# Moving the last tiles' fp4 rounding from Pool to the Vector engine, and packing the last tile's gate and up quarters two to a slot

A Trainium2 kernel in raw Bass, reviewed for correctness before it was run.

## The reference

~~~python
import numpy as np
import jax
import jax.numpy as jnp
def _softmax(x, axis=-1):
    return jax.nn.softmax(x, axis=axis)
def _gelu(x):
    return jax.nn.gelu(x, approximate=True)
def _silu(x):
    return jax.nn.silu(x)
def _sigmoid(x):
    return jax.nn.sigmoid(x)
def _layernorm(x, axis=-1, eps=1e-05):
    m = jnp.mean(x, axis=axis, keepdims=True)
    v = jnp.var(x, axis=axis, keepdims=True)
    return (x - m) / jnp.sqrt(v + eps)
def _scatter_add(tgt, idx, src, axis=0):
    return tgt.at[idx].add(src)
def _segment_sum(src, seg, n):
    return jax.ops.segment_sum(src, seg, n)
kernel_name = 'mk_xattn_ffn_d1_seqx_r4_f7fc60'
def setup_inputs(seed: int=0):
    np.random.seed(seed)
    _w = jnp.asarray
    def _rec_inputs():
        import jax
        import jax.numpy as jnp
        _rk = jax.random.key(seed)
        x = -0.0003929 + 0.9999 * jax.random.normal(jax.random.fold_in(_rk, 1), (4, 1024, 256), jnp.float32)
        _lenS = 1024 - jax.random.randint(jax.random.fold_in(_rk, 7), (4,), 0, max(1, 1024 // 4) + 1, jnp.int32)
        _lenS2 = 154 - jax.random.randint(jax.random.fold_in(_rk, 8), (4,), 0, max(1, 154 // 4) + 1, jnp.int32)
        _ctx_768P = jax.random.normal(jax.random.fold_in(_rk, 11), (4, 16, 192), jnp.float32)
        _ctx_768c = jax.random.dirichlet(jax.random.fold_in(_rk, 511), 0.3 * jnp.ones((16,), jnp.float32), (4, 154))
        _ctx_768t = jnp.einsum('bsk,bkd->bsd', _ctx_768c, _ctx_768P)
        _ctx_768t = _ctx_768t * jax.lax.rsqrt(jnp.mean(jnp.square(_ctx_768t)) + 1e-12) * 0.953939
        ctx_768 = -0.00055796 + 0.999787 * (_ctx_768t + 0.3 * jax.random.normal(jax.random.fold_in(_rk, 611), (4, 154, 192), jnp.float32))
        return (x, ctx_768)
    x, ctx_768 = _rec_inputs()
    def _L0_xattn_setup():
        import jax, jax.numpy as jnp
        import numpy as np
        HEADS = 16
        DIM_HEAD = 64
        SCALE = DIM_HEAD ** (-0.5)
        key = jax.random.key(seed)
        ks = jax.random.split(key, 6)
        B, N, C = (4, 1024, 256)
        M, Cc = (128, 192)
        inner = HEADS * DIM_HEAD
        s = lambda d: d ** (-0.5)
        return {'x': jax.random.normal(ks[0], (B, N, C), jnp.float32), 'context': jax.random.normal(ks[1], (B, M, Cc), jnp.float32), 'Wq': jax.random.normal(ks[2], (C, inner), jnp.float32) * s(C), 'Wk': jax.random.normal(ks[3], (Cc, inner), jnp.float32) * s(Cc), 'Wv': jax.random.normal(ks[4], (Cc, inner), jnp.float32) * s(Cc), 'Wo': jax.random.normal(ks[5], (inner, C), jnp.float32) * s(inner), 'bo': jnp.zeros((C,), jnp.float32)}
    _L0_xattn_all = _L0_xattn_setup()
    _L0_xattn_in = {k: v for k, v in _L0_xattn_all.items() if k in ('Wq', 'Wk', 'Wv', 'Wo', 'bo')}
    del _L0_xattn_all
    def _L0_ffn_setup():
        import jax, jax.numpy as jnp
        import numpy as np
        BLOCK = 16
        _GRID = jnp.array([0.0, 0.5, 1.0, 1.5, 2.0, 3.0, 4.0, 6.0], dtype=jnp.float32)
        _MID = jnp.array([0.25, 0.75, 1.25, 1.75, 2.5, 3.5, 5.0], dtype=jnp.float32)
        def fp4_quant_dequant(x):
            shape = x.shape
            xb = x.reshape(shape[:-1] + (shape[-1] // BLOCK, BLOCK))
            scale = jnp.max(jnp.abs(xb), axis=-1, keepdims=True) / 6.0
            scale = jnp.maximum(scale, jnp.float32(1e-12))
            xn = xb / scale
            idx = jnp.searchsorted(_MID, jnp.abs(xn))
            q = _GRID[idx] * jnp.sign(xn) * scale
            return q.reshape(shape)
        def fp4_linear(x, w):
            xq = fp4_quant_dequant(x)
            wq = fp4_quant_dequant(w)
            return jnp.einsum('bsk,nk->bsn', xq, wq)
        key = jax.random.key(seed)
        k1, k2, k3, k4 = jax.random.split(key, 4)
        H, I = (256, 704)
        x = jax.random.normal(k1, (4, 1024, H), dtype=jnp.float32)
        w_gate = jax.random.normal(k2, (I, H), dtype=jnp.float32) * 0.02
        w_up = jax.random.normal(k3, (I, H), dtype=jnp.float32) * 0.02
        w_down = jax.random.normal(k4, (H, I), dtype=jnp.float32) * 0.02
        return {'x': x, 'w_gate': w_gate, 'w_up': w_up, 'w_down': w_down}
    _L0_ffn_all = _L0_ffn_setup()
    _L0_ffn_in = {k: v for k, v in _L0_ffn_all.items() if k in ('w_gate', 'w_up', 'w_down')}
    del _L0_ffn_all
    return {'x': x, 'ctx_768': ctx_768, 'L0_xattn_Wq': _L0_xattn_in['Wq'], 'L0_xattn_Wk': _L0_xattn_in['Wk'], 'L0_xattn_Wv': _L0_xattn_in['Wv'], 'L0_xattn_Wo': _L0_xattn_in['Wo'], 'L0_xattn_bo': _L0_xattn_in['bo'], 'L0_ffn_w_gate': _L0_ffn_in['w_gate'], 'L0_ffn_w_up': _L0_ffn_in['w_up'], 'L0_ffn_w_down': _L0_ffn_in['w_down']}
def reference(x, ctx_768, L0_xattn_Wq, L0_xattn_Wk, L0_xattn_Wv, L0_xattn_Wo, L0_xattn_bo, L0_ffn_w_gate, L0_ffn_w_up, L0_ffn_w_down):
    import jax
    import jax.numpy as jnp
    def _L0_xattn_ref(x, context, Wq, Wk, Wv, Wo, bo):
        import jax, jax.numpy as jnp
        import numpy as np
        HEADS = 16
        DIM_HEAD = 64
        SCALE = DIM_HEAD ** (-0.5)
        B, N, _ = x.shape
        M = context.shape[1]
        q = (x @ Wq).reshape(B, N, HEADS, DIM_HEAD).transpose(0, 2, 1, 3)
        k = (context @ Wk).reshape(B, M, HEADS, DIM_HEAD).transpose(0, 2, 1, 3)
        v = (context @ Wv).reshape(B, M, HEADS, DIM_HEAD).transpose(0, 2, 1, 3)
        dots = jnp.einsum('bhnd,bhmd->bhnm', q, k) * SCALE
        attn = jax.nn.softmax(dots, axis=-1)
        out = jnp.einsum('bhnm,bhmd->bhnd', attn, v)
        out = out.transpose(0, 2, 1, 3).reshape(B, N, HEADS * DIM_HEAD)
        return out @ Wo + bo
    def _L0_ffn_ref(x, w_gate, w_up, w_down):
        import jax, jax.numpy as jnp
        import numpy as np
        BLOCK = 16
        _GRID = jnp.array([0.0, 0.5, 1.0, 1.5, 2.0, 3.0, 4.0, 6.0], dtype=jnp.float32)
        _MID = jnp.array([0.25, 0.75, 1.25, 1.75, 2.5, 3.5, 5.0], dtype=jnp.float32)
        def fp4_quant_dequant(x):
            shape = x.shape
            xb = x.reshape(shape[:-1] + (shape[-1] // BLOCK, BLOCK))
            scale = jnp.max(jnp.abs(xb), axis=-1, keepdims=True) / 6.0
            scale = jnp.maximum(scale, jnp.float32(1e-12))
            xn = xb / scale
            idx = jnp.searchsorted(_MID, jnp.abs(xn))
            q = _GRID[idx] * jnp.sign(xn) * scale
            return q.reshape(shape)
        def fp4_linear(x, w):
            xq = fp4_quant_dequant(x)
            wq = fp4_quant_dequant(w)
            return jnp.einsum('bsk,nk->bsn', xq, wq)
        gate = fp4_linear(x, w_gate)
        y = fp4_linear(x, w_up)
        h = jax.nn.silu(gate) * y
        return fp4_linear(h, w_down)
    x = x + _L0_xattn_ref(_layernorm(x, axis=-1), ctx_768, L0_xattn_Wq, L0_xattn_Wk, L0_xattn_Wv, L0_xattn_Wo, L0_xattn_bo)
    x = x + _L0_ffn_ref(_layernorm(x, axis=-1), L0_ffn_w_gate, L0_ffn_w_up, L0_ffn_w_down)
    return x
_drawn_inputs = setup_inputs
def setup_inputs(seed=0):
    import zlib
    import numpy as np
    out = dict(_drawn_inputs(seed))
    spreads = {'L0_xattn_bo': (0.0, 0.1)}
    factors = {}
    for name, (base, spread) in spreads.items():
        noise = np.random.default_rng([zlib.crc32(name.encode()), seed]).standard_normal(out[name].shape)
        drawn = base * np.exp(spread * noise) if base else spread * noise
        out[name] = jnp.asarray(drawn.astype(out[name].dtype))
    for name, factor in factors.items():
        out[name] = (out[name] * factor).astype(out[name].dtype)
    return out
~~~

## The kernel before

This version passed the check below.

Parts that the change does not touch are left out, as marked.

~~~python
from contextlib import ExitStack
import concourse.bass as bass
from concourse import mybir
ALU = mybir.AluOpType
ACT = mybir.ActivationFunctionType
AX_X = mybir.AxisListType.X
F32 = mybir.dt.float32
F32R = mybir.dt.float32r
U32 = mybir.dt.uint32
P = 128
BLOCK = 16
EPS = 1e-5
EXPONENT = 0x7F800000
STEP = 1.5 * 2.0**22
TIES_DOWN = 1.0 - 2.0**-22
LEAST_SCALE = 1e-12
def xattn_ffn_kernel(nc: bass.Bass, x, ctx_768, Wq, Wk, Wv, Wo, bo, w_gate, w_up, w_down, out):
    NB, N, C = x.shape
    _, M, CC = ctx_768.shape
    INNER = Wq.shape[1]
    F = w_gate.shape[0]
    D = 64
    H = INNER // D
    SCALE = float(D) ** -0.5
    KT = C // P
    PAIRS = H // 2
    GROUPS = H // 4
    TILES = NB * N // P
    TPB = N // P
    PPB = TPB // 2
    SLOTS = PAIRS
    REM = 32
    MP = P + REM
    UM = 2 * M
    FT = -(-F // P)
    FP = FT * P
    Q = 4
    QF = F // Q
    QB = QF // BLOCK
    CTX_T = -(-NB * M // P)
# ... lines 41 to 45 left out
    with ExitStack() as stack:
        def sb(name, shape, dt=F32):
            return stack.enter_context(nc.sbuf_tensor(name, shape, dt))
        def sem(name):
            return stack.enter_context(nc.semaphore(name))
# ... lines 51 to 57 left out
        WGU = sb("WGU", [P, KT, 2, 2, F], F32R)
        WD = sb("WD", [P, FT, 2 * C], F32R)
        K_sb = [sb(f"K_{n}", [P, PAIRS, UM], F32R) for n in ("hi", "lo")]
        VT = sb("VT", [P, PAIRS, 2 * MP])
# ... lines 62 to 92 left out
        RAW_IN = [0, 1, 2, 0, 1, 0, 1, 0]
        raw = [eh[:, :], y_xn[:, :], x1_both[:, :, :].rearrange("p i n -> p (i n)")]
        raw_c, raw_s = [hc, hn], [hsc[:, :], gu[:, 0, 0:F // BLOCK]]
        def bank(name):
            return stack.enter_context(nc.psum_tensor(name, [P, 512], F32))
# ... lines 98 to 100 left out
        BANKS = {"q": ps_q, "0": ps_g[0], "1": ps_g[1]}
        FIRST_K = "0101"
        def ctx_bank(r):
            return (ps_s[0], ps_s[1], ps_t, ps_g[0], ps_o)[r]
        ld_ctx, ld_w, ld_wkv, ld_wo, ld_wq, ld_bo = (
            sem(n) for n in ("ld_ctx", "ld_w", "ld_wkv", "ld_wo", "ld_wq", "ld_bo"))
        ld_raw = [sem("ld_raw0"), sem("ld_raw1"), sem("ld_raw2")]
        ld_xa = [sem("ld_xa0"), sem("ld_xa1")]
        ld_xr = [sem("ld_xr0"), sem("ld_xr1")]
        st_y = [sem("st_y0"), sem("st_y1")]
        pad_p, cpad_v, ident_p, pow_p = sem("pad_p"), sem("cpad_v"), sem("ident_p"), sem("pow_p")
        pre_mm, pre_ev, wq_hi, wq_lo, ppad_v = (sem(n) for n in ("pre_mm", "pre_ev", "wq_hi", "wq_lo", "ppad_v"))
        raw_v, raw_p, raw_mm, raw_hi, raw_lo = (sem(n) for n in ("raw_v", "raw_p", "raw_mm", "raw_hi", "raw_lo"))
        k_mm, k_hi, k_lo, v_mm, v_ev = (sem(n) for n in ("k_mm", "k_hi", "k_lo", "v_mm", "v_ev"))
        b_mm, b_hi, b_lo = sem("b_mm"), sem("b_hi"), sem("b_lo")
        ln1_v, ln1_p, xln1_a = sem("ln1_v"), sem("ln1_p"), sem("xln1_a")
        xT_mm, xT_hi, xT_lo = sem("xT_mm"), sem("xT_hi"), sem("xT_lo")
        q_mm, q_hi, q_lo = sem("q_mm"), sem("q_hi"), sem("q_lo")
        s_mm, max_v, exp_a, rsum_v, norm_p = (sem(n) for n in ("s_mm", "max_v", "exp_a", "rsum_v", "norm_p"))
        t_mm, pT_hi, pT_lo, o_mm = sem("t_mm"), sem("pT_hi"), sem("pT_lo"), sem("o_mm")
        xr_p, x1_v, ln2_v, ln2_p, xln2_a = (sem(n) for n in ("xr_p", "x1_v", "ln2_v", "ln2_p", "xln2_a"))
        xq_v, xq_p, xqT_mm, xqT_hi, xqT_lo = (sem(n) for n in ("xq_v", "xq_p", "xqT_mm", "xqT_hi", "xqT_lo"))
        gu_mm, th_a, silu_v, h_v = (sem(n) for n in ("gu_mm", "th_a", "silu_v", "h_v"))
        hq_v, hq_p, hqT_mm, hqT_hi, hqT_lo = (sem(n) for n in ("hq_v", "hq_p", "hqT_mm", "hqT_hi", "hqT_lo"))
        d_mm, y_a, y_v = sem("d_mm"), sem("y_a"), sem("y_v")
        block = stack.enter_context(nc.Block())
        def some(count):
            return not isinstance(count, int) or count > 0
        def schedule(eng, step):
            step(0, 0, before=False, gate=False, down=False, out_=False, setup=("start", 0))
            step(0, 1, gate=False, down=False, out_=False, setup=("settle", 0))
            step(1, 0, down=False, out_=False)
            step(1, 1, out_=False)
            step(2, 0)
            step(2, 1)
            with eng.Fori(1, NB) as b:
# ... lines 137 to 140 left out
                with eng.Fori(1, PPB - 1) as j:
                    step(b * PPB + j, 0)
                    step(b * PPB + j, 1)
            end = TILES // 2
            step(end - 1, 0, ahead=False)
            step(end - 1, 1, ahead=False, queries=False)
            step(end, 0, own=False)
            step(end, 1, own=False, before=False)
            step(end + 1, 0, own=False, before=False, gate=False)
            step(end + 1, 1, own=False, before=False, gate=False, down=False)
        Q_SLOTS = [{0: 4, 1: 5, 2: 6, 4: 7}, {0: 0, 1: 1, 3: 2, 6: 3}]
        def q_unit(par, k):
            return Q_SLOTS[par].get(k)
        JOBS = {
            "start": {1: [("V", 0, "0"), ("V", 1, "1")], 2: [("A", 0, "0"), ("C", 0, "1")],
                      3: [("D", 0, "q"), ("V", 2, "0"), ("V", 3, "1")], 4: [("A", 1, "0"), ("C", 1, "1")],
                      5: [("A", 2, "0"), ("C", 2, "1"), ("D", 1, "q")], 6: [("A", 3, "0")], 7: [("C", 3, "1")]},
            "v": {0: [("V", 0, "0")], 1: [("V", 1, "1")], 3: [("V", 2, "q")], 5: [("V", 3, "q")]},
            "k": {2: [("K", 0, "q")], 4: [("K", 1, "q")], 7: [("K", 2, "0"), ("A", 0, "1")]},
            "roll": {0: [("C", 0, "0"), ("D", 0, "1")], 1: [("A", 1, "0"), ("K", 3, "1")], 3: [("C", 1, "q")],
                     5: [("A", 2, "q")], 6: [("C", 2, "q"), ("D", 1, "0")], 7: [("A", 3, "q"), ("C", 3, "1")]},
            "settle": {},
        }
        B_ORDER = [("A", 0), ("C", 0), ("D", 0), ("A", 1), ("C", 1), ("A", 2), ("C", 2), ("D", 1), ("A", 3), ("C", 3)]
        B_AT = {job: n for n, job in enumerate(B_ORDER)}
        B_JOBS = len(B_ORDER)
        B_NEED = [1, 3, 4, 5, 6, 8, 9, 10]
        KV = PAIRS // 2
        def jobs_at(setup, k):
            return JOBS[setup[0]].get(k, []) if setup else []
        def jobs_before(setup, k):
            if not setup or k > 0:
                return jobs_at(setup, k - 1)
            kind, b = setup
            if kind == "roll":
                return JOBS["k"][SLOTS - 1]
            if kind == "settle":
                return JOBS["start" if isinstance(b, int) else "roll"].get(SLOTS - 1, [])
            return []
        def job_done(kind, i, b):
# ... lines 181 to 185 left out
        DOWN = C // P
        CHUNKS = DOWN + FT
        RAW_N = [F] * DOWN + [2 * C] * FT
        RAW_AT = [0, 1, 3, 5, 7, 10, 12, 15]
        TURN_AT = [3, 4, 5, 7, 8, 9, 10, 13, 15, 18]
        RAW_T = [0]
        for c in range(CHUNKS):
            RAW_T.append(RAW_T[-1] + (2 if c < DOWN else 1))
        RAW_LD = [16 * (1 if c < DOWN else 2) for c in range(CHUNKS)]
# ... lines 195 to 230 left out
        def _(sp):
# ... lines 232 to 266 left out
            load_w(Wv)
            sp.dma_start(bo_all[:, :], bo.rearrange("(a n) -> a n", a=1).to_broadcast([P, C])).then_inc(ld_bo, 16)
            load_xr(0, bass.ts(0, P))
            load_xr(1, bass.ts(1, P))
# ... lines 271 to 349 left out
        def _(pool):
# ... lines 351 to 356 left out
            for v in (eh, y_xn, hn):
                pool.memset(v[:, F:FP], 0.0).then_inc(pad_p, 1)
            def fp4(v, c, scale, done, before, ready, stages=range(3)):
                b = v.rearrange("p (b k) -> p b k", k=BLOCK)
                for i in stages:
                    if i == 0:
                        pool.wait_ge(*ready)
                        pool.tensor_tensor(v, v, c, ALU.add).then_inc(done, 1)
                    else:
                        pool.wait_ge(done, before + i)
                    if i == 1:
                        pool.tensor_tensor(v, v, c, ALU.subtract).then_inc(done, 1)
                    if i == 2:
                        pool.tensor_tensor(b, b, scale.unsqueeze(2).to_broadcast(list(b.shape)), ALU.mult)\
                            .then_inc(done, 1)
            def rstd(mv, rs, nm, ready, done, before):
                pool.wait_ge(*ready)
                pool.tensor_tensor(rs, rs, mv[:, 1:2], ALU.add).then_inc(done, 1)
                pool.tensor_tensor(nm, mv[:, 0:1], minus, ALU.mult).then_inc(done, 1)
                pool.wait_ge(done, before + 2)
                pool.tensor_tensor(rs, rs, pow_arg, ALU.pow).then_inc(done, 1)
                pool.wait_ge(done, before + 3)
                pool.tensor_tensor(nm, nm, rs, ALU.mult).then_inc(done, 1)
            pool.wait_ge(pow_p, 2)
            for n in range(2):
# ... lines 382 to 385 left out
            def round_chunk(c):
                n = RAW_N[c]
                fp4(raw[RAW_IN[c]][:, 0:n], raw_c[c % 2][:, 0:n], raw_s[c % 2][:, 0:n // BLOCK], raw_p, 3 * c,
                    (raw_v, 6 * c + 6))
            def normalise(t, u):
                pool.wait_ge(rsum_v, PAIRS * t + u + 1)
                unit = probs[:, 2 * u:2 * u + 2, 0:M]
                pool.tensor_tensor(unit, unit, rsum[:, 2 * u:2 * u + 2].unsqueeze(2)
                                   .to_broadcast([P, 2, M]), ALU.mult).then_inc(norm_p, 1)
            def quantise_hidden(n, stages):
                fp4(hn[:, 0:F], hc[:, :], hsc[:, :], hq_p, 3 * n, (hq_v, 9 * n + 9), stages)
            def step(pair, par, own=True, before=True, gate=True, down=True, out_=True, ahead=True, queries=True,
                     setup=None):
                t = 2 * pair + par
                e, f, d = t - 1, t - 2, t - 3
                for k in range(SLOTS):
                    if before and k == 0:
                        normalise(e, PAIRS - 1)
                    if own and k >= 1:
                        normalise(t, k - 1)
                    if raw_at(t, k, 2) is not None:
                        round_chunk(raw_at(t, k, 2))
                    if own and k == 0:
                        pool.wait_ge(ld_xr[par], 16 * (pair + 1))
                        if isinstance(t, int) and t == 0:
                            pool.wait_ge(ld_bo, 16)
                        pool.tensor_tensor(xr[par][:, :], xr[par][:, :], bo_all[:, :], ALU.add).then_inc(xr_p, 1)
                    if down and 1 <= k < 4:
                        quantise_hidden(d, (k - 1,))
                    if own and ahead and k == 3:
                        rstd(mv1, rs1, nm1, (ln1_v, 3 * t + 12), ln1_p, 4 * t + 12)
                    if before and k == 4:
                        rstd(mv2, rs2, nm2, (ln2_v, 3 * e + 3), ln2_p, 4 * e)
                    if before and k == 6:
                        pool.wait_ge(xq_v, 6 * e + 4)
                        xb = xn.rearrange("p (b k) -> p b k", k=BLOCK)
                        pool.tensor_tensor(xb, xb, xri[:, :].unsqueeze(2).to_broadcast(list(xb.shape)), ALU.mult)\
                            .then_inc(xq_p, 1)
                    if before and k == 7:
                        fp4(xn, xc, xsc[:, :], xq_p, 4 * e + 1, (xq_v, 6 * e + 6))
            schedule(pool, step)
        @block.scalar
        def _(act):
            def hi_part(dst, src, ready, done):
                act.wait_ge(*ready)
                act.activation(dst, src, ACT.Copy).then_inc(done, 1)
            def q_hi_part(pair, u):
                hi_part(q_sb[0][:, u, :], ps_q[:, 0:2 * P], (q_mm, PAIRS * pair + u + 1), q_hi)
            def take_hi(job, b):
                kind, i, bank_ = job
                if kind == "V":
                    act.wait_ge(v_mm, KV * b + i + 1)
                    if isinstance(b, int) and i == 0:
                        act.wait_ge(pad_p, 4)
                    for s in range(2):
                        h = slice(D * s, D * s + D)
                        ins = act.activation(VT[h, 2 * i:2 * i + 2, s * MP:s * MP + M],
                                             pair_of(BANKS[bank_], M)[h], ACT.Copy)
                    ins.then_inc(v_ev, 1)
                if kind == "K":
                    act.wait_ge(k_mm, KV * b + i + 1)
                    if isinstance(b, int) and i == 0:
                        act.wait_ge(cpad_v, 4)
                    for s in range(2):
                        h = slice(D * s, D * s + D)
                        ins = act.activation(k_dst(0, i, s), pair_of(BANKS[bank_], M)[h], ACT.Copy)
                    ins.then_inc(k_hi, 1)
# ... lines 453 to 470 left out
            for i in range(KV):
                n = slice(i * 2 * P, (i + 1) * 2 * P)
                if i == 0:
                    act.wait_ge(ld_wq, 16)
                act.activation(Wq_sb[0][:, :, n], Wq_raw[:, :, n], ACT.Copy, scale=SCALE).then_inc(wq_hi, 1)
            layer_norm1_out(2, 0)
            for i in range(KV):
# ... lines 478 to 486 left out
            def step(pair, par, own=True, before=True, gate=True, down=True, out_=True, ahead=True, queries=True,
                     setup=None):
                t = 2 * pair + par
                e, f, d = t - 1, t - 2, t - 3
                for k in range(SLOTS):
                    if before and k < 3:
                        weights_hi(e, k + PAIRS - 3)
                    if own and k >= 3:
                        weights_hi(t, k - 3)
                    if gate and k == 2:
                        hi_part(xqT[0][:, :, :], parts(ps_m, KT), (xqT_mm, f + 1), xqT_hi)
                    if down and k in (5, 6):
                        r = k - 5
                        hi_part(hqT[0][:, 3 * r:3 * r + 3, :], parts(ps_m, 3), (hqT_mm, 2 * d + r + 1), hqT_hi)
                    if own and ahead and par == 0 and k == 7:
                        hi_part(xT_all(0), parts(ps_m, 4), (xT_mm, pair + 2), xT_hi)
                    if own and queries and q_unit(par, k - 1) is not None:
                        q_hi_part(pair + par, q_unit(par, k - 1))
                    for job in jobs_before(setup, k):
                        take_hi(job, setup[1])
                    if gate and 3 <= k < Q + 3:
                        q = k - 3
                        quarter = slice(q * QF, (q + 1) * QF)
                        if q == 0 and not some(f):
                            act.wait_ge(raw_mm, RAW_T[CHUNKS])
                        elif q == 0:
                            act.wait_ge(hq_v, 9 * f - 2)
                        act.wait_ge(gu_mm, Q * f + q + 1)
                        act.activation(eh[:, quarter], ps_g[q % 2][:, 0:QF], ACT.Tanh, scale=0.5).then_inc(th_a, 1)
                    if own:
                        act.wait_ge(max_v, PAIRS * t + k + 1)
                        for s in range(2):
                            h = 2 * k + s
                            ins = act.activation(probs[:, h, 0:M], ps_s[k % 2][:, s * M:(s + 1) * M], ACT.Exp,
# ... lines 521 to 524 left out
                    if before and k == 5:
                        act.wait_ge(ln2_p, 4 * e + 4)
                        if some(e):
                            act.wait_ge(xqT_mm, e)
                        act.activation(xn, x1[1 - par], ACT.Identity, bias=nm2[:, :], scale=rs2[:, :])\
                           .then_inc(xln2_a, 1)
                    if turn_at(t, k, 0) is not None:
                        chunk_hi(turn_at(t, k, 0))
                    if down and k == 2:
                        at = pair - 2 + par
                        act.wait_ge(x1_v, d + 1)
# ... lines 536 to 540 left out
        def _(dve):
            def lo_part(dst, src, hi, ready, done):
                dve.wait_ge(*ready)
                dve.tensor_tensor(dst, src, hi.bitcast(F32), ALU.subtract).then_inc(done, 1)
            def q_lo_part(pair, u):
                lo_part(q_sb[1][:, u, :], ps_q[:, 0:2 * P], q_sb[0][:, u, :], (q_hi, PAIRS * pair + u + 1), q_lo)
            def take_lo(job, b):
                kind, i, bank_ = job
                if kind == "K":
                    dve.wait_ge(k_hi, KV * b + i + 1)
                    for s in range(2):
                        h = slice(D * s, D * s + D)
                        ins = dve.tensor_tensor(k_dst(1, i, s), pair_of(BANKS[bank_], M)[h],
                                                k_dst(0, i, s).bitcast(F32), ALU.subtract)
                    ins.then_inc(k_lo, 1)
                if kind in ("A", "C", "D"):
                    lo_part(b_dst(1, kind, i), pair_of(BANKS[bank_], C), b_dst(0, kind, i),
                            (b_hi, job_done(kind, i, b)[1]), b_lo)
            def stats(src, st, mv, rs, ready, v, before):
                dve.wait_ge(*ready)
                dve.bn_stats(st, src).then_inc(v, 1)
                dve.wait_ge(v, before + 1)
                dve.memset(rs, EPS).then_inc(v, 1)
                dve.bn_aggr(mv, st).then_inc(v, 1)
            def largest(src, am, v):
                dve.tensor_reduce(am, src.rearrange("p (b k) -> p b k", k=BLOCK), AX_X, ALU.max,
                                  apply_absolute_value=True).then_inc(v, 1)
            def fp4_scales(am, sc, ri, v, before):
                dve.wait_ge(v, before + 1)
                dve.tensor_scalar(sc, am, 1.0 / 6.0, LEAST_SCALE, ALU.mult, ALU.max).then_inc(v, 1)
                dve.wait_ge(v, before + 2)
                dve.reciprocal(ri, sc).then_inc(v, 1)
            def scaled(dst, src, ri, v, before):
                b = src.rearrange("p (b k) -> p b k", k=BLOCK)
                dve.wait_ge(v, before + 3)
                dve.scalar_tensor_tensor(dst.rearrange("p (b k) -> p b k", k=BLOCK), b, TIES_DOWN,
                                         ri.unsqueeze(2).to_broadcast(list(b.shape)), ALU.mult, ALU.mult)\
                    .then_inc(v, 1)
            def power(n_, c, ready, v):
                dve.wait_ge(*ready)
                dve.tensor_scalar(c.bitcast(U32), n_.bitcast(U32), EXPONENT, None, ALU.bitwise_and).then_inc(v, 1)
            def rounder(c, v, before):
                dve.wait_ge(v, before + 5)
                dve.tensor_scalar(c, c, STEP, STEP, ALU.mult, ALU.max).then_inc(v, 1)
            def layer_norm1(n, par, pairs):
                if some(n):
                    dve.wait_ge(xln1_a, n)
                stats(xa[par][:, :], st1, mv1, rs1, (ld_xa[par], 16 * pairs), ln1_v, 3 * n)
            for half in range(2):
                h = slice(D - D * half, P - D * half)
                dve.memset(ctxT[h, 1 + half, :], 0.0).then_inc(cpad_v, 1)
            layer_norm1(0, 0, 1)
            for part in range(2):
                dve.memset(K_sb[part][:, :, :].bitcast(F32), 0.0).then_inc(cpad_v, 1)
            layer_norm1(1, 1, 1)
            lo_part(xT_all(1), parts(ps_m, 4), xT_all(0), (xT_hi, 1), xT_lo)
            for i in range(KV):
                n = slice(i * 2 * P, (i + 1) * 2 * P)
                dve.wait_ge(wq_hi, i + 1)
                dve.scalar_tensor_tensor(Wq_sb[1][:, :, n], Wq_raw[:, :, n], SCALE, Wq_sb[0][:, :, n].bitcast(F32),
                                         ALU.mult, ALU.subtract).then_inc(wq_lo, 1)
            layer_norm1(2, 0, 2)
            dve.wait_ge(wq_lo, KV)
# ... lines 604 to 607 left out
            def chunk_scales(c):
                dve.wait_ge(*raw_loaded(c))
                nb = RAW_N[c] // BLOCK
                if c >= 2:
                    dve.wait_ge(raw_p, 3 * (c - 1))
                largest(raw[RAW_IN[c]][:, 0:RAW_N[c]], hri[:, 0:nb], raw_v)
                fp4_scales(hri[:, 0:nb], raw_s[c % 2][:, 0:nb], hri[:, 0:nb], raw_v, 6 * c)
            def chunk_divide(c):
                n = RAW_N[c]
# ... lines 617 to 628 left out
            def invert_sums(t, u):
                dve.wait_ge(exp_a, PAIRS * t + u + 1)
                dve.reciprocal(rsum[:, 2 * u:2 * u + 2], sums[:, 2 * u:2 * u + 2]).then_inc(rsum_v, 1)
            def silu(n, q):
                quarter = slice(q * QF, (q + 1) * QF)
                dve.wait_ge(th_a, Q * n + q + 1)
                dve.scalar_tensor_tensor(gu[:, q % 2, :], eh[:, quarter], 1.0, ps_g[q % 2][:, 0:QF],
                                         ALU.add, ALU.mult).then_inc(silu_v, 1)
            def hidden(n, q):
                quarter = slice(q * QF, (q + 1) * QF)
                dve.wait_ge(silu_v, Q * n + q + 1)
                dve.scalar_tensor_tensor(eh[:, quarter], ps_g[q % 2][:, QF:2 * QF], 0.5, gu[:, q % 2, :],
                                         ALU.mult, ALU.mult).then_inc(h_v, 1)
            def step(pair, par, own=True, before=True, gate=True, down=True, out_=True, ahead=True, queries=True,
                     setup=None):
                t = 2 * pair + par
                e, f, d, c = t - 1, t - 2, t - 3, t - 4
                for k in range(SLOTS):
# ... lines 647 to 652 left out
                    if own and k >= 3:
                        weights_lo(t, k - 3)
                    if gate and k == 2:
                        lo_part(xqT[1][:, :, :], parts(ps_m, KT), xqT[0][:, :, :], (xqT_hi, f + 1), xqT_lo)
                    if down and k in (5, 6):
                        r = k - 5
                        lo_part(hqT[1][:, 3 * r:3 * r + 3, :], parts(ps_m, 3), hqT[0][:, 3 * r:3 * r + 3, :],
                                (hqT_hi, 2 * d + r + 1), hqT_lo)
                    if own:
                        dve.wait_ge(s_mm, PAIRS * t + k + 1)
# ... lines 663 to 665 left out
                    if out_ and k == 0:
                        dve.wait_ge(d_mm, c + 1)
                        dve.wait_ge(y_a, c + 1)
                        dve.tensor_tensor(y[par], y[par], ps_m[:, 0:C], ALU.add).then_inc(y_v, 1)
                    if own and ahead and par == 0 and k == 7:
                        lo_part(xT_all(1), parts(ps_m, 4), xT_all(0), (xT_hi, pair + 2), xT_lo)
                    if own and queries and q_unit(par, k - 1) is not None:
                        q_lo_part(pair + par, q_unit(par, k - 1))
                    for job in jobs_before(setup, k):
                        take_lo(job, setup[1])
                    if turn_at(t, k, 1) is not None:
                        chunk_lo(turn_at(t, k, 1))
                    if before and k == 4:
                        if some(e):
                            dve.wait_ge(xln2_a, e)
                        stats(x1[1 - par], st2, mv2, rs2, (x1_v, e + 1), ln2_v, 3 * e)
                    if gate and 3 <= k < Q + 3:
                        silu(f, k - 3)
                    if own and ahead and k == 2:
                        layer_norm1(t + 3, 1 - par, pair + 2 + par)
                    if gate and 3 <= k < Q + 3:
                        hidden(f, k - 3)
                    if down and k == 0:
                        if some(d):
                            dve.wait_ge(hqT_mm, 2 * d)
                        scaled(hn[:, 0:F], eh[:, 0:F], hri[:, :], hq_v, 9 * d + 3)
                        if gate:
                            dve.wait_ge(xq_p, 4 * f + 4)
                        power(hn[:, 0:F], hc[:, :], (hq_v, 9 * d + 7), hq_v)
                    if down and k == 1:
                        rounder(hc[:, :], hq_v, 9 * d + 3)
                    if raw_at(t, k, 1) is not None:
                        chunk_divide(raw_at(t, k, 1))
                    if raw_at(t, k, 0) is not None:
                        chunk_scales(raw_at(t, k, 0))
                    if before and k == 5:
                        dve.wait_ge(xln2_a, e + 1)
                        if some(e):
                            dve.wait_ge(xq_p, 4 * e)
                        largest(xn, xri[:, :], xq_v)
                        fp4_scales(xri[:, :], xsc[:, :], xri[:, :], xq_v, 6 * e)
                        dve.wait_ge(xq_v, 6 * e + 3)
                        dve.tensor_scalar(xri[:, :], xri[:, :], TIES_DOWN, None, ALU.mult).then_inc(xq_v, 1)
                    if before and k == 3:
                        dve.wait_ge(o_mm, PAIRS * (e + 1))
                        dve.wait_ge(xr_p, e + 1)
                        if some(d + 1):
                            dve.wait_ge(y_a, d + 1)
                        elif not some(e):
                            dve.wait_ge(raw_mm, RAW_T[3])
                        dve.tensor_tensor(x1[1 - par], xr[1 - par][:, :], ps_o[:, 0:C], ALU.add).then_inc(x1_v, 1)
                    if gate and 4 <= k < Q + 4:
                        q = k - 4
                        dve.wait_ge(h_v, Q * f + q + 1)
                        largest(eh[:, q * QF:(q + 1) * QF], hri[:, q * QB:(q + 1) * QB], hq_v)
                    if before and k == 6:
                        if down:
                            dve.wait_ge(hq_p, 3 * d + 2)
                        if isinstance(t, int) and t == 1:
                            dve.wait_ge(raw_p, 3 * 6 + 2)
                        power(xn, xc, (xq_p, 4 * e + 1), xq_v)
                        rounder(xc, xq_v, 6 * e)
                    if gate and k == 7:
                        if some(f):
                            dve.wait_ge(hq_p, 3 * f)
                        fp4_scales(hri[:, :], hsc[:, :], hri[:, :], hq_v, 9 * f + 3)
            schedule(dve, step)
        @block.tensor
        def _(pe):
            m_before = [None]
            def m_free(otherwise, mine):
                wait = (m_before[0] if isinstance(mine[1], int) else None) or otherwise
                if wait:
                    pe.wait_ge(*wait)
                m_before[0] = mine if isinstance(mine[1], int) else None
            def transposes(src, n, done, at=0):
                for j in range(n):
                    ins = pe.transpose(ps_m[:, (at + j) * P:(at + j + 1) * P], src[:, j * P:(j + 1) * P], ident[:, :])
                if done is not None:
                    ins.then_inc(done, 1)
            def both_transposes():
                for k in range(KT):
# ... lines 748 to 752 left out
            def free(name):
                if name in held:
                    pe.wait_ge(*held.pop(name))
            def project(ps, w, half, i, b, done):
                for n in range(2):
                    u = 2 * i + n
                    cols = slice(u * P, (u + 1) * P)
                    pe.matmul(ps[:, n * M:(n + 1) * M], w[:, cols], ctxT[:, 0, bass.ts(b, M)], start=True, stop=False)
                    ins = pe.matmul(ps[:, n * M:(n + 1) * M], Wkv_sb[:, cols], ctxT[:, 1 + half, bass.ts(b, M)],
                                    start=False, stop=True)
                ins.then_inc(done, 1)
            def b_block(ps, block):
                u, at = block // 5 * 2, block % 5 * P
# ... lines 766 to 772 left out
            def make(job, b):
# ... lines 774 to 776 left out
                if kind == "V":
                    if i == 0:
                        pe.wait_ge(ld_w, 32 * b if some(b) else 32)
                    if isinstance(b, int) and i == 0:
                        pe.wait_ge(pad_p, 4)
# ... lines 782 to 786 left out
                if kind in ("A", "C", "D"):
                    if isinstance(b, int) and i == 0:
                        pe.wait_ge(ld_wo, 16)
                    pe.wait_ge(v_ev, KV * b + (2 * i + 2 if kind == "D" else i + 1))
                    for n, block in enumerate(b_blocks(kind, i)):
                        ins = b_block(ps[:, n * C:(n + 1) * C], block)
# ... lines 793 to 850 left out
            def attend(t, u, setup):
# ... lines 852 to 863 left out
                ins.then_inc(o_mm, 1)
            def gate_up(f, q):
                free(str(q % 2))
                if q == 0:
# ... lines 868 to 873 left out
                terms = [(x_, a, k) for k in range(KT) for x_, a in ((hi, 0), (hi, 1), (lo, 0))]
                for i, (x_, a, k) in enumerate(terms):
                    ins = pe.matmul(ps_g[q % 2][:, 0:2 * QF], x_[:, k, :], WGU[:, k, a, :, q * QF:(q + 1) * QF],
                                    start=(i == 0), stop=(i == len(terms) - 1))
                ins.then_inc(gu_mm, 1)
            def down_product(d, otherwise):
                m_free(otherwise, (y_v, d + 1))
                pe.wait_ge(hqT_lo, 2 * d + 2)
                hi, lo = hqT
                for j in range(FT):
# ... lines 884 to 888 left out
            def step(pair, par, own=True, before=True, gate=True, down=True, out_=True, ahead=True, queries=True,
                     setup=None):
                t = 2 * pair + par
                e, f, d = t - 1, t - 2, t - 3
                kind = setup[0] if setup else None
                for k in range(SLOTS):
                    if own:
                        scores(t, pair, par, k, setup)
                    if before and k < 4:
                        attend(e, k + PAIRS - 4, setup if kind == "settle" else None)
                    if own and k >= 4:
                        attend(t, k - 4, setup if kind in ("start", "roll") else None)
                    if before and k < 2:
                        turn_probs(e, k + PAIRS - 2)
                    if own and k >= 2:
                        turn_probs(t, k - 2)
                    if gate and k == 1:
                        pe.wait_ge(xq_p, 4 * f + 4)
                        m_free((y_v, d), (xqT_lo, f + 1))
                        transposes(xn, KT, xqT_mm)
                    if down and k in (4, 5):
                        r = k - 4
                        if r == 0:
                            pe.wait_ge(hq_p, 3 * d + 3)
                        m_free((xqT_lo, e) if r == 0 else (hqT_lo, 2 * d + 1), (hqT_lo, 2 * d + r + 1))
                        transposes(hn[:, 3 * r * P:3 * (r + 1) * P], 3, hqT_mm)
                    if own and ahead and par == 0 and k == 6:
                        pe.wait_ge(xln1_a, t + 4)
                        m_free((hqT_lo, 2 * d + 2), (xT_lo, pair + 2))
                        both_transposes()
                    if gate and 2 <= k <= Q + 1:
                        gate_up(f, k - 2)
                    if down and k == 7:
                        down_product(d, (xT_lo, pair + 2) if par == 0 else (hqT_lo, 2 * d + 2))
                    if own and queries and q_unit(par, k) is not None:
                        q_product(pair + par, q_unit(par, k))
                    if kind == "v" and k < 2:
                        pe.wait_ge(h_v, Q * f)
                    if kind == "k" and k == 7 or kind == "roll" and k >= 6:
                        pe.wait_ge(h_v, Q * f + (Q if k == 7 else Q - 1))
                    if kind in ("v", "k", "start", "roll"):
                        made = [u + 1 for at, u in Q_SLOTS[par].items() if at <= k]
                        if made and any(job[2] == "q" for job in jobs_at(setup, k)):
                            pe.wait_ge(q_lo, PAIRS * (pair + par) + max(made))
                    for job in jobs_at(setup, k):
                        make(job, setup[1])
                    if turn_at(t, k, 0) is not None:
                        chunk_transposes(turn_at(t, k, 0))
            schedule(pe, step)
            assert m_before[0] is not None
_INS = ['x', 'ctx_768', 'L0_xattn_Wq', 'L0_xattn_Wk', 'L0_xattn_Wv', 'L0_xattn_Wo', 'L0_xattn_bo',
        'L0_ffn_w_gate', 'L0_ffn_w_up', 'L0_ffn_w_down']
_OUTS = [((4, 1024, 256), 'float32')]
def kernel(**inputs):
# ... lines 943 to 948 left out
    for name in _INS:
        a = _np.ascontiguousarray(inputs[name])
        arrays[f"in_{name}_dram"] = a
        args.append(nc.dram_tensor(f"in_{name}_dram", a.shape, _mybir.dt.from_np(a.dtype), kind="ExternalInput").ap())
    for i, (shape, dtype) in enumerate(_OUTS):
        dt = _mybir.dt.from_np(_np.dtype(dtype))
        args.append(nc.dram_tensor(f"out_{i}_dram", shape, dt, kind="ExternalOutput").ap())
# ... lines 956 to 959 left out
~~~

## The change

The pipeline drain at the end of the kernel leaves the Vector engine with spare time, while Pool's slower elementwise passes sit on the critical path. The change therefore rounds the last tile's `xn` and the last two tiles' `hn` to fp4 on the Vector engine through a new `round_fp4`. The last `x` tile signals through `xq_v`. The hidden tiles signal through a new semaphore, `hl_v`, in two pieces so that PE can start the first three transposes early. When no attention work remains (`before=False`), `quarters` issues the gate and up work two quarters per slot instead of one.

~~~diff
--- before.py
+++ after.py
@@ -120,9 +120,9 @@
         t_mm, pT_hi, pT_lo, o_mm = sem("t_mm"), sem("pT_hi"), sem("pT_lo"), sem("o_mm")
         xr_p, x1_v, ln2_v, ln2_p, xln2_a = (sem(n) for n in ("xr_p", "x1_v", "ln2_v", "ln2_p", "xln2_a"))
         xq_v, xq_p, xqT_mm, xqT_hi, xqT_lo = (sem(n) for n in ("xq_v", "xq_p", "xqT_mm", "xqT_hi", "xqT_lo"))
         gu_mm, th_a, silu_v, h_v = (sem(n) for n in ("gu_mm", "th_a", "silu_v", "h_v"))
-        hq_v, hq_p, hqT_mm, hqT_hi, hqT_lo = (sem(n) for n in ("hq_v", "hq_p", "hqT_mm", "hqT_hi", "hqT_lo"))
+        hq_v, hq_p, hl_v, hqT_mm, hqT_hi, hqT_lo = (sem(n) for n in ("hq_v", "hq_p", "hl_v", "hqT_mm", "hqT_hi", "hqT_lo"))
         d_mm, y_a, y_v = sem("d_mm"), sem("y_a"), sem("y_v")
         block = stack.enter_context(nc.Block())
         def some(count):
             return not isinstance(count, int) or count > 0
@@ -150,8 +150,16 @@
             step(end + 1, 1, own=False, before=False, gate=False, down=False)
         Q_SLOTS = [{0: 4, 1: 5, 2: 6, 4: 7}, {0: 0, 1: 1, 3: 2, 6: 3}]
         def q_unit(par, k):
             return Q_SLOTS[par].get(k)
+        def quarters(before, k):
+            if before:
+                return [k - 2] if 2 <= k < Q + 2 else []
+            return {2: [0, 1], 3: [2, 3]}.get(k, [])
+        def round_x_on_dve(e):
+            return isinstance(e, int) and e == TILES - 1
+        def round_h_on_dve(d):
+            return isinstance(d, int) and d >= TILES - 2
         JOBS = {
             "start": {1: [("V", 0, "0"), ("V", 1, "1")], 2: [("A", 0, "0"), ("C", 0, "1")],
                       3: [("D", 0, "q"), ("V", 2, "0"), ("V", 3, "1")], 4: [("A", 1, "0"), ("C", 1, "1")],
                       5: [("A", 2, "0"), ("C", 2, "1"), ("D", 1, "q")], 6: [("A", 3, "0")], 7: [("C", 3, "1")]},
@@ -409,20 +417,20 @@
                         pool.wait_ge(ld_xr[par], 16 * (pair + 1))
                         if isinstance(t, int) and t == 0:
                             pool.wait_ge(ld_bo, 16)
                         pool.tensor_tensor(xr[par][:, :], xr[par][:, :], bo_all[:, :], ALU.add).then_inc(xr_p, 1)
-                    if down and 1 <= k < 4:
+                    if down and 1 <= k < 4 and not round_h_on_dve(d):
                         quantise_hidden(d, (k - 1,))
                     if own and ahead and k == 3:
                         rstd(mv1, rs1, nm1, (ln1_v, 3 * t + 12), ln1_p, 4 * t + 12)
                     if before and k == 4:
                         rstd(mv2, rs2, nm2, (ln2_v, 3 * e + 3), ln2_p, 4 * e)
-                    if before and k == 6:
+                    if before and k == 6 and not round_x_on_dve(e):
                         pool.wait_ge(xq_v, 6 * e + 4)
                         xb = xn.rearrange("p (b k) -> p b k", k=BLOCK)
                         pool.tensor_tensor(xb, xb, xri[:, :].unsqueeze(2).to_broadcast(list(xb.shape)), ALU.mult)\
                             .then_inc(xq_p, 1)
-                    if before and k == 7:
+                    if before and k == 7 and not round_x_on_dve(e):
                         fp4(xn, xc, xsc[:, :], xq_p, 4 * e + 1, (xq_v, 6 * e + 6))
             schedule(pool, step)
         @block.scalar
         def _(act):
@@ -503,10 +511,9 @@
                     if own and queries and q_unit(par, k - 1) is not None:
                         q_hi_part(pair + par, q_unit(par, k - 1))
                     for job in jobs_before(setup, k):
                         take_hi(job, setup[1])
-                    if gate and 3 <= k < Q + 3:
-                        q = k - 3
+                    for q in quarters(before, k - 1) if gate else []:
                         quarter = slice(q * QF, (q + 1) * QF)
                         if q == 0 and not some(f):
                             act.wait_ge(raw_mm, RAW_T[CHUNKS])
                         elif q == 0:
@@ -581,8 +588,16 @@
                 dve.tensor_scalar(c.bitcast(U32), n_.bitcast(U32), EXPONENT, None, ALU.bitwise_and).then_inc(v, 1)
             def rounder(c, v, before):
                 dve.wait_ge(v, before + 5)
                 dve.tensor_scalar(c, c, STEP, STEP, ALU.mult, ALU.max).then_inc(v, 1)
+            def round_fp4(v, c, scale, ready, done, before):
+                b = v.rearrange("p (b k) -> p b k", k=BLOCK)
+                dve.wait_ge(*ready)
+                dve.tensor_tensor(v, v, c, ALU.add).then_inc(done, 1)
+                dve.wait_ge(done, before + 1)
+                dve.tensor_tensor(v, v, c, ALU.subtract).then_inc(done, 1)
+                dve.wait_ge(done, before + 2)
+                dve.tensor_tensor(b, b, scale.unsqueeze(2).to_broadcast(list(b.shape)), ALU.mult).then_inc(done, 1)
             def layer_norm1(n, par, pairs):
                 if some(n):
                     dve.wait_ge(xln1_a, n)
                 stats(xa[par][:, :], st1, mv1, rs1, (ld_xa[par], 16 * pairs), ln1_v, 3 * n)
@@ -678,23 +693,29 @@
                     if before and k == 4:
                         if some(e):
                             dve.wait_ge(xln2_a, e)
                         stats(x1[1 - par], st2, mv2, rs2, (x1_v, e + 1), ln2_v, 3 * e)
-                    if gate and 3 <= k < Q + 3:
-                        silu(f, k - 3)
+                    for q in quarters(before, k - 1) if gate else []:
+                        silu(f, q)
                     if own and ahead and k == 2:
                         layer_norm1(t + 3, 1 - par, pair + 2 + par)
-                    if gate and 3 <= k < Q + 3:
-                        hidden(f, k - 3)
+                    for q in quarters(before, k - 1) if gate else []:
+                        hidden(f, q)
                     if down and k == 0:
                         if some(d):
                             dve.wait_ge(hqT_mm, 2 * d)
                         scaled(hn[:, 0:F], eh[:, 0:F], hri[:, :], hq_v, 9 * d + 3)
-                        if gate:
+                        if gate and round_x_on_dve(f):
+                            dve.wait_ge(xq_v, 6 * f + 9)
+                        elif gate:
                             dve.wait_ge(xq_p, 4 * f + 4)
                         power(hn[:, 0:F], hc[:, :], (hq_v, 9 * d + 7), hq_v)
                     if down and k == 1:
                         rounder(hc[:, :], hq_v, 9 * d + 3)
+                        if round_h_on_dve(d):
+                            for i, n in enumerate((slice(0, 3 * P), slice(3 * P, F))):
+                                nb = slice(n.start // BLOCK, n.stop // BLOCK)
+                                round_fp4(hn[:, n], hc[:, n], hsc[:, nb], (hq_v, 9 * d + 9), hl_v, 6 * (d - TILES + 2) + 3 * i)
                     if raw_at(t, k, 1) is not None:
                         chunk_divide(raw_at(t, k, 1))
                     if raw_at(t, k, 0) is not None:
                         chunk_scales(raw_at(t, k, 0))
@@ -703,29 +724,33 @@
                         if some(e):
                             dve.wait_ge(xq_p, 4 * e)
                         largest(xn, xri[:, :], xq_v)
                         fp4_scales(xri[:, :], xsc[:, :], xri[:, :], xq_v, 6 * e)
-                        dve.wait_ge(xq_v, 6 * e + 3)
-                        dve.tensor_scalar(xri[:, :], xri[:, :], TIES_DOWN, None, ALU.mult).then_inc(xq_v, 1)
+                        if round_x_on_dve(e):
+                            scaled(xn, xn, xri[:, :], xq_v, 6 * e)
+                        else:
+                            dve.wait_ge(xq_v, 6 * e + 3)
+                            dve.tensor_scalar(xri[:, :], xri[:, :], TIES_DOWN, None, ALU.mult).then_inc(xq_v, 1)
                     if before and k == 3:
                         dve.wait_ge(o_mm, PAIRS * (e + 1))
                         dve.wait_ge(xr_p, e + 1)
                         if some(d + 1):
                             dve.wait_ge(y_a, d + 1)
                         elif not some(e):
                             dve.wait_ge(raw_mm, RAW_T[3])
                         dve.tensor_tensor(x1[1 - par], xr[1 - par][:, :], ps_o[:, 0:C], ALU.add).then_inc(x1_v, 1)
-                    if gate and 4 <= k < Q + 4:
-                        q = k - 4
+                    for q in quarters(before, k - 2) if gate else []:
                         dve.wait_ge(h_v, Q * f + q + 1)
                         largest(eh[:, q * QF:(q + 1) * QF], hri[:, q * QB:(q + 1) * QB], hq_v)
                     if before and k == 6:
                         if down:
                             dve.wait_ge(hq_p, 3 * d + 2)
                         if isinstance(t, int) and t == 1:
                             dve.wait_ge(raw_p, 3 * 6 + 2)
-                        power(xn, xc, (xq_p, 4 * e + 1), xq_v)
+                        power(xn, xc, (xq_v, 6 * e + 4) if round_x_on_dve(e) else (xq_p, 4 * e + 1), xq_v)
                         rounder(xc, xq_v, 6 * e)
+                        if round_x_on_dve(e):
+                            round_fp4(xn, xc, xsc[:, :], (xq_v, 6 * e + 6), xq_v, 6 * e + 6)
                     if gate and k == 7:
                         if some(f):
                             dve.wait_ge(hq_p, 3 * f)
                         fp4_scales(hri[:, :], hsc[:, :], hri[:, :], hq_v, 9 * f + 3)
@@ -902,23 +927,28 @@
                         turn_probs(e, k + PAIRS - 2)
                     if own and k >= 2:
                         turn_probs(t, k - 2)
                     if gate and k == 1:
-                        pe.wait_ge(xq_p, 4 * f + 4)
+                        if round_x_on_dve(f):
+                            pe.wait_ge(xq_v, 6 * f + 9)
+                        else:
+                            pe.wait_ge(xq_p, 4 * f + 4)
                         m_free((y_v, d), (xqT_lo, f + 1))
                         transposes(xn, KT, xqT_mm)
                     if down and k in (4, 5):
                         r = k - 4
-                        if r == 0:
+                        if round_h_on_dve(d):
+                            pe.wait_ge(hl_v, 6 * (d - TILES + 2) + 3 * r + 3)
+                        elif r == 0:
                             pe.wait_ge(hq_p, 3 * d + 3)
                         m_free((xqT_lo, e) if r == 0 else (hqT_lo, 2 * d + 1), (hqT_lo, 2 * d + r + 1))
                         transposes(hn[:, 3 * r * P:3 * (r + 1) * P], 3, hqT_mm)
                     if own and ahead and par == 0 and k == 6:
                         pe.wait_ge(xln1_a, t + 4)
                         m_free((hqT_lo, 2 * d + 2), (xT_lo, pair + 2))
                         both_transposes()
-                    if gate and 2 <= k <= Q + 1:
-                        gate_up(f, k - 2)
+                    for q in quarters(before, k) if gate else []:
+                        gate_up(f, q)
                     if down and k == 7:
                         down_product(d, (xT_lo, pair + 2) if par == 0 else (hqT_lo, 2 * d + 2))
                     if own and queries and q_unit(par, k) is not None:
                         q_product(pair + par, q_unit(par, k))
~~~

## The check

The check is the build for the chip, then a run in the instruction-level simulator with its race detector on. The run must end, and the outputs must be finite and agree with the reference within bounds. The ways it can end:

A. it passes
B. a data race: two accesses to the same memory (SBUF, PSUM or DRAM) that nothing orders, a PSUM bank conflict among them
C. a semaphore race: a wait that different increments can meet, or an increment or clear that is not ordered with a wait and can change what the wait sees
D. deadlock or hang: instructions wait on each other for ever, whether the build finds the cycle, the simulator stops, or the run times out
E. NaN or inf turns up in an output or on the way
F. wrong values: finite, but they differ from the reference by more than the check allows
G. a read of memory that was never written or still holds another tile's data, or an access out of bounds
H. the build refuses the kernel: no space, an operand or instruction that the hardware rules do not allow, or a check of the builder such as low-precision accumulation
I. the chip stops the program with an error

## The review, before the run

Constants: TILES = 32, Q = 4, F = 704, `end` = 16. The changed paths are step(16,0) with t=32, e=31, f=30, d=29; step(16,1) with t=33, f=31, d=30; and step(17,0) with t=34, d=31. All three have integer `t`, so both predicates take effect there. Inside the `Fori` loops they are false.

**Semaphore `hq_p`: least trusted.** Pool is its only visible incrementer, three per tile, through `quantise_hidden`. The new guard `not round_h_on_dve(d)` skips d=30 and d=31. Tiles 0..29 give a final value of 3·30 = 90. Its waiters:
- PE `pe.wait_ge(hq_p, 3 * d + 3)`: replaced by `hl_v` for d≥30. The last use is d=29, which needs 90. Safe.
- DVE k=6 `dve.wait_ge(hq_p, 3 * d + 2)`: needs `before`. The last use is step 32 with d=29, which needs 89. Safe.
- DVE k=7, `if gate and k == 7: if some(f): dve.wait_ge(hq_p, 3 * f)`: unchanged. At step 32, f=30 needs 90, which is met. At step(16,1) `gate` is still true and f=31, so it needs 93. Those last three increments were Pool's rounding of tile 30, which this same step now skips.

Nothing else raises `hq_p`: `round_fp4` increments `hl_v` or `xq_v`, and the weight chunks use `raw_p`. DVE therefore stops for ever before the last `fp4_scales` into `hsc`. Tile 31 is never scaled, rounded or multiplied, and its output is never stored. The wait protected `hsc` from being overwritten while Pool read it. For tile 30 that reader is now DVE itself, so the wait should have moved to `hl_v` or been dropped.

**`xq_v` / `xq_p`, e=31.** `largest` gives 6e+1, `fp4_scales` gives 6e+2 and 6e+3, `scaled` 6e+4, `power` 6e+5, `rounder` 6e+6, and `round_fp4` 6e+7..6e+9. PE and DVE wait for 6f+9 with f=31. Pool skips both of its `xq_p` uses. The entry wait `xq_p` ≥ 4e = 124 is met by tiles 0..30. Safe.

**`hl_v`.** The base is 0 for d=30 and 6 for d=31. The two halves raise it to 3 and 6 above the base, and PE waits for 3r+3 above the base. The slices 0:384 and 384:704 cover 24 and 20 whole blocks. The padding in `hn[:, F:FP]` is untouched. Safe.

**Buffers `hn`, `hc`, `eh`.** `scaled` waits for `hqT_mm` ≥ 2d before rewriting `hn`. `hc` is rewritten only after `xq_v` 6f+9, so a share with `xc` is covered. Tanh waits for `hq_v` ≥ 9f−2, which is `scaled` of the previous tile, before it overwrites `eh`. Safe.

**Quarters.** With `before` true, every index equals the old one (k−2 on PE, k−3 for tanh, silu and hidden, k−4 for `largest`). At step 33, PE issues quarters 0,1 at k=2 and 2,3 at k=3. Tanh and silu take them at k=3 and 4, and `largest` at k=4 and 5. Silu 0,1 use separate `gu` halves and PSUM banks, and hidden 0,1 run before silu 2. PE's quarter 2 needs only hidden 0, which depends on quarters already issued. There is no cycle here. `largest` still makes four increments before k=7.

**Numerics, space, legality.** The arithmetic matches the hidden-layer path (`TIES_DOWN`, add and subtract of the power, scale). All new operands are fp32 in SBUF and start at partition 0. One more semaphore fits within the 256 on the core, of which some are reserved. No new unwritten reads were found.

No earlier race was found on the way to step 33, k=7.

Chances: A 3%, B 2%, C 1%, D 91%, E 0.5%, F 1%, G 0.5%, H 0.5%, I 0.5%.
Forecast: D.

## The result

The version deadlocked.

~~~text
DeadlockException: Deadlock detected!
simulate(): machine quiescent with 7 timeline(s) still parked — deadlock:
  core 0 I-10009: parked on DeviceAcquire { device: Engine { engine: Activation, component: WAIT_STAGE }, role: OTHER, parts: DeviceParts { mask: 65535, mode: 0 } }
  core 0 I-10021: parked on SemWait { wait: SyncWait { sync_type: semaphore, id: 96, ant_name: Some("barrier_Pool_Activation_PE_DVE_SP_gather"), wait_mode: sem_ge_imm, wait_value: Some(4), wait_reg: None }, receive_overhead_ns: 8 }
  core 0 I-3211: parked on SemWait { wait: SyncWait { sync_type: semaphore, id: 172, ant_name: Some("hqT_mm"), wait_mode: sem_ge_imm, wait_value: Some(63), wait_reg: None }, receive_overhead_ns: 8 }
  core 0 I-3213: parked on DeviceAcquire { device: Engine { engine: Activation, component: WAIT_STAGE }, role: OTHER, parts: DeviceParts { mask: 65535, mode: 0 } }
  core 0 I-398: parked on SemWait { wait: SyncWait { sync_type: semaphore, id: 177, ant_name: Some("y_v"), wait_mode: sem_ge_imm, wait_value: Some(31), wait_reg: None }, receive_overhead_ns: 0 }
  core 0 I-5889: parked on SemWait { wait: SyncWait { sync_type: semaphore, id: 170, ant_name: Some("hq_p"), wait_mode: sem_ge_imm, wait_value: Some(93), wait_reg: None }, receive_overhead_ns: 11 }
  core 0 I-9978: parked on SemWait { wait: SyncWait { sync_type: semaphore, id: 171, ant_name: Some("hl_v"), wait_mode: sem_ge_imm, wait_value: Some(9), wait_reg: None }, receive_overhead_ns: 12 }
  The program has branches, so an instruction said to be still to come may never run.
  Core 0: DVE is stuck at I-5889 (EventSemaphore, just before kernel.py:577): hq_p (Sem170) is 90 and must be >= 93. Everything found on this core that adds to it has run; PL I-1468 (TensorTensor, kernel.py:378) is the last in program order.
  Core 0: PE is stuck at I-9978 (EventSemaphore, just before kernel.py:768): hl_v (Sem171) is 6 and must be >= 9. DVE I-5904 (TensorTensor, kernel.py:595) would add 1, but comes 9 instructions after I-5889, where DVE is stuck; 5 more instructions would add to it.
  Core 0: SP is stuck at I-398 (DMACopy, kernel.py:295): y_v (Sem177) is 30 and must be >= 31. DVE I-5895 (TensorTensor, kernel.py:684) would add 1, but comes 4 instructions after I-5889, where DVE is stuck; 1 more instruction would add to it.
  Core 0: ACT is stuck at I-3211 (Activation, kernel.py:439): hqT_mm (Sem172) is 62 and must be >= 63. PE I-9981 (Matmult, kernel.py:768) would add 1, but comes 3 instructions after I-9978, where PE is stuck; 1 more instruction would add to it.
[cut]
~~~

## The repair

A later version passed the same check. Against the failing version:

~~~diff
--- before.py
+++ after.py
@@ -745,19 +745,21 @@
                         if down:
                             dve.wait_ge(hq_p, 3 * d + 2)
                         if isinstance(t, int) and t == 1:
                             dve.wait_ge(raw_p, 3 * 6 + 2)
                         power(xn, xc, (xq_v, 6 * e + 4) if round_x_on_dve(e) else (xq_p, 4 * e + 1), xq_v)
                         rounder(xc, xq_v, 6 * e)
                         if round_x_on_dve(e):
                             round_fp4(xn, xc, xsc[:, :], (xq_v, 6 * e + 6), xq_v, 6 * e + 6)
                     if gate and k == 7:
-                        if some(f):
+                        if round_h_on_dve(f - 1):
+                            dve.wait_ge(hl_v, 6 * (f - TILES + 2))
+                        elif some(f):
                             dve.wait_ge(hq_p, 3 * f)
                         fp4_scales(hri[:, :], hsc[:, :], hri[:, :], hq_v, 9 * f + 3)
             schedule(dve, step)
         @block.tensor
         def _(pe):
             m_before = [None]
             def m_free(otherwise, mine):
                 wait = (m_before[0] if isinstance(mine[1], int) else None) or otherwise
                 if wait:
~~~

## Why

**The fault.** The change takes increments away from `hq_p` but leaves one of its waits at the old count. On Pool the new guard reads `if down and 1 <= k < 4 and not round_h_on_dve(d):`, and `round_h_on_dve` is true for integer `d >= TILES - 2`, which is 30 and 31. Each tile that Pool rounds adds three to `hq_p`, so tiles 0 to 29 bring it to 90. The replacement, `round_fp4` on the Vector engine, counts those two tiles on `hl_v` instead.

The Vector engine still held, unchanged:

`if gate and k == 7:` / `if some(f):` / `dve.wait_ge(hq_p, 3 * f)`

Here f = t − 2. At `step(end, 0, ...)`, t = 32 and f = 30, so the wait is for 90 and is met. At `step(end, 1, ...)`, t = 33 and f = 31, so the wait is for 93. The three missing increments are those for d = 30, which Pool used to issue at k = 1, 2 and 3 of that same step, before this wait in the schedule. They no longer exist. The tool says the same: `hq_p (Sem170) is 90 and must be >= 93`, and everything found that adds to it has run.

**Not a cycle.** DVE waits for increments that no engine has left to give. PE, ACT and SP queue behind DVE, each at a place that comes later in the schedule:

- **PE.** In the step with t = 34, k = 4, it waits for `hl_v` ≥ 9 (d = 31, r = 0: 6 + 0 + 3). DVE would pass 6 only in its `round_fp4` at k = 1 of that step, after the blocked k = 7 of the step before. The value 6 is tile 30's rounding, done at k = 1 of the step with t = 33.
- **ACT.** At k = 5 with d = 31 it waits for `hqT_mm` ≥ 2·31 + 0 + 1 = 63 and finds 62, because PE has not issued that transpose.
- **SP.** A DMA waits for `y_v` ≥ 31 and finds 30. The increment belongs to c = 30, at k = 0 of the step with t = 34, also behind the blocked wait. Tile 30's output is held up as well as tile 31's.

**The repair.** It changes this one place. `if round_h_on_dve(f - 1):` asks whether the previous tile was rounded on DVE. For f = 31 that is tile 30, and the wait becomes `hl_v` ≥ 6·(31 − 32 + 2) = 6. Both halves of tile 30's `round_fp4` reach that value six slots earlier in DVE's own order. For f = 30, `f - 1` is 29, so the `elif` keeps the wait for 90. Inside the loops `f` is not an integer, so the old wait stands there too.

This is a cure and not a silencing. The old wait kept `fp4_scales` from overwriting `hsc` before the previous tile's last multiply had read it. The new count of 6 is reached only when that multiply, now on DVE, has completed. The diff has no other lines.

**Not settled.** Dropping the wait for f = 31 would also remove the one wait shown that can never be met, and both the reader and the writer of `hsc` are on DVE by then. That version was not run, so neither its end nor the race detector's view of it is known. The log as printed, which is cut, does not say which engine sits on the barrier semaphore.

## On a chip

A chip would hang too: the wait for 93 can never be met because the code issues only 90 increments, so the last two tiles would not be stored. This rests on the count in the code and on the Trainium skill's "Debugging Trainium Hangs", which lists unsatisfiable semaphore waits as a cause of kernel hangs; no chip run is shown.

## The review in hindsight

The review was right, and the semaphore count decided it. It listed every wait on `hq_p` in the printed PE and DVE code (Pool's own waits inside `fp4` are skipped together with its increments) after finding that Pool now skips tiles 30 and 31, set the final value at 90, and evaluated each wait at its last trip: "At step(16,1) `gate` is still true and f=31, so it needs 93." The tool reports exactly 90 against 93. It also named what the wait was for, the reuse of `hsc`, and proposed moving it to `hl_v`, which is what the repair does. The other remedy it offered, dropping the wait, was not run.

One statement of the consequence is too narrow: "Tile 31 is never scaled, rounded or multiplied, and its output is never stored." Tile 30's output is lost too. Its final add, `dve.tensor_tensor(y[par], y[par], ps_m[:, 0:C], ALU.add).then_inc(y_v, 1)`, runs at t = 34, k = 0, with c = t − 4 = 30, after the blocked wait in DVE's order. The log shows it as `y_v` at 30 where 31 is needed.

## What to carry to other kernels

When work for some trips moves to another engine or another semaphore, write down the old semaphore's new final value and evaluate every wait on it at its last live trip. Look especially for waits indexed by a different tile than the guard: here the guard tested `d`, while the wait used `f` at a later slot to protect a buffer from the tile before. Check whether such a reuse wait should follow the reader to the semaphore that now counts it, as it does in the repaired version.
